# A change to a kernel

A Trainium2 kernel in Tile for eight cores. Each change is traced through the code before it is run; then its result is given, and at the end why.

## The inputs

From the reference program:

~~~python
kernel_name = 'mk_flamingo_gated_d1_seqx_r2_3557a7'
~~~

The reference program's inputs, by name, type and shape, before any split over the cores:

~~~text
x: bfloat16 [16, 512, 512]
ctx_1024: bfloat16 [16, 512, 512]
g_xattn: bfloat16 [1]
g_ffn: bfloat16 [1]
L0_xattn_Wq: bfloat16 [512, 1024]
L0_xattn_Wk: bfloat16 [512, 1024]
L0_xattn_Wv: bfloat16 [512, 1024]
L0_xattn_Wo: bfloat16 [1024, 512]
L0_ffn_W_r: bfloat16 [512, 512]
L0_ffn_W_k: bfloat16 [512, 512]
L0_ffn_W_v: bfloat16 [512, 512]
L0_ffn_mu_r: bfloat16 [512]
L0_ffn_mu_k: bfloat16 [512]
~~~

## The kernel

This version passes the check below.

~~~python
from concourse import mybir
import concourse.bass as bass
from concourse.libnrt import PhysicalAddress, get_dma_mask_from_physical, logical_to_physical_core_id
F32 = mybir.dt.float32
BF = mybir.dt.bfloat16
I32 = mybir.dt.int32
AF = mybir.ActivationFunctionType
ALU = mybir.AluOpType
B = 2
S = 512
D = 512
H = 16
NP = 8
VW = 66
EPS = 1e-5
CLAMP = 60.0
SUM_LO, SUM_HI = 1e-18, 1e25
def input_shard_spec():
    ax = ("core_a", "core_b", "hbm")
    return {"x": (ax, None, None), "ctx_1024": (ax, None, None)}
def kernel(tc, ins, outs):
    nc = tc.nc
    out = outs[0]
    x_d, c_d = ins["x"], ins["ctx_1024"]
    groups = [list(range(8))]
    with (
        tc.sbuf_pool(name="const", bufs=1) as cst,
        tc.sbuf_pool(name="work", bufs=2) as wk,
        tc.sbuf_pool(name="recv", bufs=1) as rp,
        tc.psum_pool(name="ps_s", bufs=2) as ps_s,
        tc.psum_pool(name="ps_m", bufs=2) as ps_m,
        tc.psum_pool(name="ps_o", bufs=1) as ps_o,
        tc.psum_pool(name="ps_t", bufs=1) as ps_t,
    ):
        x_sb = [cst.tile([128, 4, D], BF, name=f"x{b}") for b in range(B)]
        c_sb = [wk.tile([128, 4, D], BF, name="raw", bufs=3) for b in range(B)]
        wq = cst.tile([128, 4, 1024], BF, name="wq")
        wk_ = cst.tile([128, 4, 1024], BF, name="wk_")
        wv = cst.tile([128, 4, 1024], BF, name="wv")
        wo = cst.tile([128, 8, D], BF, name="wo")
        wfrT = cst.tile([128, 4, 4, 128], BF, name="wfrT")
        wfkT = cst.tile([128, 4, 4, 128], BF, name="wfkT")
        wfvT = cst.tile([128, 4, 4, 128], BF, name="wfvT")
        def load_act(dst, src, b, lo=0, hi=4):
            nc.sync.dma_start(out=dst[:, lo:hi, :],
                              in_=src[b].rearrange("(t p) d -> p t d", p=128)[:, lo:hi, :])
        def load_w(dst, name, lo=None, hi=None):
            src = ins[name].rearrange("(c p) n -> p c n", p=128)
            if lo is None:
                nc.sync.dma_start(out=dst[:], in_=src)
            else:
                nc.sync.dma_start(out=dst[:, :, lo:hi], in_=src[:, :, lo:hi])
        load_act(c_sb[0], c_d, 0, 0, 2)
        load_act(c_sb[0], c_d, 0, 2, 4)
        load_w(wk_, "L0_xattn_Wk", 0, 256)
        load_act(x_sb[0], x_d, 0)
        load_w(wk_, "L0_xattn_Wk", 256, 512)
        load_w(wq, "L0_xattn_Wq", 0, 512)
        load_w(wv, "L0_xattn_Wv", 0, 512)
        load_w(wk_, "L0_xattn_Wk", 512, 1024)
        load_w(wq, "L0_xattn_Wq", 512, 1024)
        load_w(wv, "L0_xattn_Wv", 512, 1024)
        mu = cst.tile([128, 2, 4], BF, name="mu")
        g_raw = cst.tile([128, 2], BF, name="g_raw")
        wfk = wk.tile([128, 4, D], BF, name="raw", bufs=3)
        load_w(wfk, "L0_ffn_W_k")
        load_act(c_sb[1], c_d, 1)
        load_act(x_sb[1], x_d, 1)
        load_w(wo, "L0_xattn_Wo")
        nc.sync.dma_start(out=mu[:, 0, :], in_=ins["L0_ffn_mu_r"].rearrange("(c p) -> p c", p=128))
        nc.sync.dma_start(out=mu[:, 1, :], in_=ins["L0_ffn_mu_k"].rearrange("(c p) -> p c", p=128))
        nc.sync.dma_start(out=g_raw[:, 0:1], in_=ins["g_xattn"][:].partition_broadcast(128))
        nc.sync.dma_start(out=g_raw[:, 1:2], in_=ins["g_ffn"][:].partition_broadcast(128))
        wfr = wk.tile([128, 4, D], BF, name="raw", bufs=3)
        load_w(wfr, "L0_ffn_W_r")
        wfv = wk.tile([128, 4, D], BF, name="raw", bufs=3)
        load_w(wfv, "L0_ffn_W_v")
        ident = cst.tile([128, 128], BF, name="ident")
        nc.gpsimd.memset(ident[:], 1.0)
        nc.gpsimd.affine_select(ident[:], ident[:], [[-1, 128]], ALU.is_equal, 0.0,
                                base=0, channel_multiplier=1)
        power = cst.tile([128, 4], F32, name="power")
        nc.gpsimd.memset(power[:], -0.5)
        vaug = [cst.tile([128, 4, H, VW], BF, name=f"vaug{b}") for b in range(B)]
        nc.gpsimd.memset(vaug[0][:, :, :, 64:66], 1.0)
        band = cst.tile([128, 2, 384], BF, name="band")
        nc.gpsimd.memset(band[:], 8.0 * CLAMP)
        for lo, sgn in ((0, -1), (256, 1)):
            blk = band[:, :, lo:lo + 128]
            nc.gpsimd.affine_select(blk, blk, [[0, 2], [sgn, 128]], ALU.is_ge, -16384.0,
                                    base=0, channel_multiplier=-sgn)
        nc.gpsimd.memset(vaug[1][:, :, :, 64:66], 1.0)
        every = [rp.tile([128, 7, D], BF, name=f"every{i}") for i in range(3)]
        every += [rp.tile([128, 7, D // 2], BF, name=f"half{i}") for i in range(2)]
        for e in every:
            nc.gpsimd.memset(e[:].rearrange("p r d -> p (r d)").bitcast(F32), 0.0)
        ones = cst.tile([128, 128], BF, name="ones")
        nc.gpsimd.memset(ones[:], 1.0)
        flags = cst.tile([128, 8, 4], F32, name="flags")
        flag = cst.tile([128, 1], I32, name="flag")
        mub = cst.tile([128, 2, 4, 128], BF, name="mub")
        gt = cst.tile([128, 2], F32, name="gt")
        mu32 = cst.tile([128, 4], F32, name="mu32")
        rcs = cst.tile([128, 32, 4], F32, name="rcs")
        def small_consts():
            nc.scalar.activation(gt[:], g_raw[:], AF.Tanh)
            nc.gpsimd.tensor_scalar(gt[:, 1:2], gt[:, 1:2], 0.5, None, ALU.mult)
            for p in range(3, NP):
                nc.gpsimd.tensor_scalar(wo[:, p, :], wo[:, p, :], gt[:, 0:1], None, ALU.mult)
            nc.gpsimd.tensor_copy(mu32[:], mu[:, 0, :])
            nc.gpsimd.tensor_copy(mub[:], mu[:].unsqueeze(3).to_broadcast([128, 2, 4, 128]))
        def gate_ops():
            for p in range(3):
                yield nc.vector.tensor_scalar(wo[:, p, :], wo[:, p, :], gt[:, 0:1], None, ALU.mult)
        def rstd_ops(var, n, res):
            h = wk.tile([128, n], F32, name=f"nv{n}", bufs=3)
            y = wk.tile([128, n], F32, name=f"ny{n}", bufs=4)
            res.append(y)
            nc.gpsimd.tensor_scalar(h[:], var, EPS, None, ALU.add)
            yield nc.gpsimd.tensor_tensor(y[:], h[:], power[:, 0:n], ALU.pow)
        def transpose_block(dst, src, on_act=False, wide=False):
            if wide:
                pt = ps_m.tile([128, 512], F32, name="pm")[:].bitcast(BF)
            else:
                pt = ps_t.tile([128, 512], BF, name="pt")
            for c in range(4):
                nc.tensor.transpose(pt[:, c * 128:(c + 1) * 128], src[:, c * 128:(c + 1) * 128], ident[:])
            res = pt[:, 0:512].rearrange("p (c t) -> p c t", c=4)
            if on_act:
                nc.scalar.activation(dst, res, AF.Copy)
            else:
                nc.vector.tensor_copy(dst, res)
        def stats(mv, src):
            st = wk.tile([128, 6], F32, name="st")
            nc.vector.bn_stats(st[:], src)
            nc.vector.bn_aggr(mv, st[:])
        cT = [None] * B
        xnT = [None] * B
        def flip_many(dst, srcs, pt, act, scale=None):
            for k, src in enumerate(srcs):
                for c in range(4):
                    o = k * 512 + c * 128
                    nc.tensor.transpose(pt[:, o:o + 128], src[:, c * 128:(c + 1) * 128], ident[:])
            n = len(srcs)
            res = pt.rearrange("p (t c q) -> p t c q", t=n, c=4)
            if act:
                nc.scalar.activation(dst[:, 0:act], res[:, 0:act], AF.Copy, scale=1.0 if scale is None else scale)
            if act < n:
                nc.vector.tensor_copy(dst[:, act:n], res[:, act:n])
        def flip_pair(dst, srcs, act, scale=None):
            pt = ps_m.tile([128, 512], F32, name="pm")[:].bitcast(BF)
            flip_many(dst, srcs, pt, act, scale)
        def prep_c(b, t):
            if cT[b] is None:
                cT[b] = wk.tile([128, 4, 4, 128], BF, name="cT")
            flip_pair(cT[b][:, t:t + 2], [c_sb[b][:, t + k, :] for k in range(2)], 2)
        mv4 = {}
        def prep_x_ops(b, t, g=2):
            mv = wk.tile([128, g, 2], F32, name=f"mv{g}", bufs=2)
            sts = []
            for k in range(g):
                st = wk.tile([128, 6], F32, name="st", bufs=4)
                yield nc.vector.bn_stats(st[:], x_sb[b][:, t + k, :])
                sts.append(st)
            for k in range(g):
                yield nc.vector.bn_aggr(mv[:, k, :], sts[k][:])
            res = []
            for k in range(0, g, 2):
                mvs[b, t + k] = (mv[:, k:k + 2, :], res, k)
            yield from rstd_ops(mv[:, :, 1], g, res)
        mvs = {}
        def norm_x_ops(b, t):
            mv, (rs,), o = mvs[b, t]
            xn = wk.tile([128, 2, D], BF, name="xn2")
            mvs[b, t] = xn
            for k in range(2):
                yield nc.vector.tensor_scalar(xn[:, k, :], x_sb[b][:, t + k, :], mv[:, k, 0:1], rs[:, o + k:o + k + 1],
                                              ALU.subtract, ALU.mult)
        def prep_x(b, t, act=1):
            if xnT[b] is None:
                xnT[b] = wk.tile([128, 4, 4, 128], BF, name="xnT")
            xn = mvs.pop((b, t))
            flip_pair(xnT[b][:, t:t + 2], [xn[:, k, :] for k in range(2)], act)
        def transpose_weight(raw, dst, t, scale=None, act=2):
            flip_pair(dst[:, t:t + 2], [raw[:, t + k, :] for k in range(2)], act, scale)
        def proj_v(b, t, n):
            pm = ps_m.tile([128, 512], F32, name="pm")
            for c in range(4):
                nc.tensor.matmul(pm[:], lhsT=cT[b][:, t, c, :],
                                 rhs=wv[:, c, n * 512:(n + 1) * 512], start=c == 0, stop=c == 3)
            nc.scalar.activation(vaug[b][:, t, n * 8:(n + 1) * 8, 0:64],
                                 pm[:].rearrange("p (h d) -> p h d", h=8), AF.Copy)
        kT, qT = {}, {}
        def proj(dst, nm, w, src, b, p):
            pm = ps_m.tile([128, 512], F32, name="pm")
            for c in range(4):
                nc.tensor.matmul(pm[:].rearrange("p (t q) -> p t q", t=4), lhsT=w[:, c, p * 128:(p + 1) * 128],
                                 rhs=src[b][:, :, c, :],
                                 start=c == 0, stop=c == 3)
            t = wk.tile([128, S], BF, name=nm, bufs=12)
            nc.scalar.activation(t[:], pm[:], AF.Copy)
            dst[b, p] = t
        def proj_k(b, p):
            proj(kT, "kT", wk_, cT, b, p)
        def proj_q(b, p):
            proj(qT, "qT", wq, xnT, b, p)
        def kblocks(i):
            return [j for j in (i - 1, i, i + 1) if 0 <= j < 4]
        def scores(b, i, p):
            js = kblocks(i)
            w = 128 * len(js)
            k, q = kT[b, p], qT[b, p]
            sp = ps_s.tile([128, 2, 512], F32, name="sp")
            for n, j in enumerate(js):
                for h in range(2):
                    nc.tensor.matmul(sp[:, h, n * 128:(n + 1) * 128],
                                     lhsT=k[64 * h:64 * h + 64, j * 128:(j + 1) * 128],
                                     rhs=q[64 * h:64 * h + 64, i * 128:(i + 1) * 128], start=True, stop=True)
            return sp
        def clamp(b, i, p, sp):
            w = 128 * len(kblocks(i))
            sc = wk.tile([128, 2, 384], F32, name="sc", bufs=3)
            off = 128 if i == 0 else 0
            nc.vector.scalar_tensor_tensor(sc[:, :, 0:w], sp[:, :, 0:w], -8.0 * CLAMP,
                                           band[:, :, off:off + w], ALU.max, ALU.min)
            return sc
        def expo(b, i, p, sc):
            w = 128 * len(kblocks(i))
            PT = wk.tile([128, 2, 384], BF, name="PT", bufs=4)
            nc.scalar.activation(PT[:, :, 0:w], sc[:, :, 0:w], AF.Exp, scale=0.125)
            return PT
        ons, pos, ots = {}, {}, {}
        def attend(b, i, p, PT):
            js = kblocks(i)
            r = b * 4 + i
            if p == 0:
                ons[r] = wk.tile([128, 1024], BF, name="on", bufs=2)
            if p % 2 == 0:
                pos[r] = ps_o.tile([128, 4, 65], F32, name="po")
            po = pos[r]
            for h in range(2):
                for n, j in enumerate(js):
                    nc.tensor.matmul(po[:, 2 * (p % 2) + h, :], lhsT=PT[:, h, n * 128:(n + 1) * 128],
                                     rhs=vaug[b][:, j, 2 * p + h, 0:65],
                                     start=n == 0, stop=n == len(js) - 1)
        def recip(b, i, p):
            r = b * 4 + i
            nc.vector.reciprocal(rcs[:, r * 4 + p // 2, :].unsqueeze(2), pos[r][:, :, 64:65])
        def scale(b, i, p):
            r = b * 4 + i
            g = p // 2
            rc = rcs[:, r * 4 + g, :].unsqueeze(2)
            nc.vector.tensor_tensor(ons[r][:, g * 256:(g + 1) * 256].rearrange("p (h d) -> p h d", h=4),
                                    pos[r][:, :, 0:64], rc.to_broadcast([128, 4, 64]), ALU.mult)
        def flip_on(r, half):
            if half == 0:
                ots[r] = wk.tile([128, 8, 128], BF, name="ot", bufs=2)
            transpose_block(ots[r][:, 4 * half:4 * half + 4, :], ons[r][:, 512 * half:512 * half + 512], on_act=True)
        x1s = {}
        x2T = {}
        mixed, kss, sgs = {}, {}, {}
        def out_proj(b, t, part=(0, 8)):
            r = b * 4 + t
            if part[0] == 0:
                pms[r] = ps_m.tile([128, 512], F32, name="pm")
            for p in range(*part):
                nc.tensor.matmul(pms[r][:], lhsT=ots[r][:, p, :], rhs=wo[:, p, :],
                                 start=p == 0, stop=p == NP - 1)
        pms, xns = {}, {}
        def norm2_ops(b, t):
            r = b * 4 + t
            x1 = wk.tile([128, D], F32, name="x1", bufs=3)
            x1s[r] = x1
            yield nc.vector.tensor_tensor(x1[:], pms.pop(r)[:], x_sb[b][:, t, :], ALU.add)
            st = wk.tile([128, 6], F32, name="st", bufs=4)
            yield nc.vector.bn_stats(st[:], x1[:])
            mv = wk.tile([128, 2], F32, name="mv1", bufs=4)
            yield nc.vector.bn_aggr(mv[:], st[:])
            res = []
            yield from rstd_ops(mv[:, 1:2], 1, res)
            xn = wk.tile([128, D], BF, name="xn", bufs=2)
            xns[r] = xn
            yield nc.vector.tensor_scalar(xn[:], x1[:], mv[:, 0:1], res[0][:], ALU.subtract, ALU.mult)
        def turn(b, t):
            r = b * 4 + t
            x2 = wk.tile([128, 4, 130], BF, name="x2T", bufs=2)
            if t == 0:
                nc.gpsimd.memset(x2[:, :, 0:2], 0.0)
            else:
                nc.vector.tensor_copy(x2[:, :, 0:2], x2T[r - 1][:, :, 128:130])
            transpose_block(x2[:, :, 2:130], xns.pop(r)[:], on_act=True, wide=r >= 4)
            x2T[r] = x2
        def mix_ops(b, t):
            r = b * 4 + t
            cur = x2T[r][:, :, 2:130]
            prv = x2T[r][:, :, 1:129]
            df = wk.tile([128, 4, 128], BF, name="df", bufs=2)
            yield nc.vector.tensor_tensor(df[:], cur, prv, ALU.subtract)
            xr = wk.tile([128, 4, 128], BF, name="xr", bufs=2)
            xk = wk.tile([128, 4, 128], BF, name="xk", bufs=2)
            if r >= 5:
                yield nc.vector.tensor_tensor(xk[:], df[:], mub[:, 1], ALU.mult)
                yield nc.vector.tensor_tensor(xk[:], xk[:], prv, ALU.add)
            else:
                nc.gpsimd.tensor_tensor(xk[:], df[:], mub[:, 1], ALU.mult)
                nc.gpsimd.tensor_tensor(xk[:], xk[:], prv, ALU.add)
            nc.gpsimd.tensor_tensor(xr[:], df[:], mub[:, 0], ALU.mult)
            nc.gpsimd.tensor_tensor(xr[:], xr[:], prv, ALU.add)
            mixed[r] = (xr, xk)
        def ffn_k(b, t):
            xr, xk = mixed[b * 4 + t]
            pk = ps_m.tile([128, 512], F32, name="pm")
            for n in range(4):
                for c in range(4):
                    nc.tensor.matmul(pk[:, n * 128:(n + 1) * 128], lhsT=wfkT[:, n, c, :],
                                     rhs=xk[:, c, :], start=c == 0, stop=c == 3)
            ks = wk.tile([128, 512], BF, name="ks")
            ka = wk.tile([128, 512], F32, name="ka", bufs=1)
            nc.scalar.activation(ka[:], pk[:], AF.Relu)
            nc.scalar.activation(ks[:], ka[:], AF.Square)
            kss[b * 4 + t] = ks
        def ffn_r(b, t):
            xr, xk = mixed[b * 4 + t]
            pr = ps_m.tile([128, 512], F32, name="pm")
            for c in range(4):
                nc.tensor.matmul(pr[:].rearrange("p (t q) -> p t q", t=4), lhsT=xr[:, c, :], rhs=wfrT[:, :, c, :],
                                 start=c == 0, stop=c == 3)
            sg = wk.tile([128, D], F32, name="sg")
            nc.scalar.activation(sg[:], pr[:], AF.Tanh, scale=0.5)
            sgs[b * 4 + t] = sg
        def ffn_v(b, t):
            ks = kss.pop(b * 4 + t)
            pv = ps_m.tile([128, 512], F32, name="pm")
            for c in range(4):
                nc.tensor.matmul(pv[:].rearrange("p (t q) -> p t q", t=4), lhsT=ks[:, c * 128:(c + 1) * 128],
                                 rhs=wfvT[:, :, c, :], start=c == 0, stop=c == 3)
            pms[b * 4 + t] = pv
        def finish_ops(b, t):
            sg, pv = sgs.pop(b * 4 + t), pms.pop(b * 4 + t)
            x1 = x1s[b * 4 + t]
            if t < 3:
                yield nc.vector.scalar_tensor_tensor(sg[:], sg[:], 1.0, pv[:], ALU.add, ALU.mult)
                y = wk.tile([128, D], BF, name="y")
                ys[b * 4 + t] = y
                yield nc.gpsimd.tensor_tensor(y[:], sg[:], x1[:], ALU.add)
                return
            y = wk.tile([128, D], BF, name="y")
            ys[b * 4 + t] = y
            eng = nc.vector if b else nc.gpsimd
            for h in range(2):
                cols = slice(h * 256, h * 256 + 256)
                yield nc.vector.scalar_tensor_tensor(sg[:, cols], sg[:, cols], 1.0, pv[:, cols], ALU.add, ALU.mult)
                yield eng.tensor_tensor(y[:, cols], sg[:, cols], x1[:, cols], ALU.add)
        ys = {}
        outv = out.rearrange("(r b) s d -> b s r d", r=8)
        def gather(cc, b, t, y):
            rows = slice(t * 128, (t + 1) * 128)
            parts = [(t, 0, D)] if t < 3 else [(3, 0, 256), (4, 256, 512)]
            if t == 3:
                nc.scalar.dma_start(out=outv[b, rows, 0, :], in_=y[:])
            for arm in tc.SwitchCoreId([mybir.EngineType.Pool, mybir.EngineType.SP], n=256):
                first = arm.logical - arm.logical % 8
                phys = [logical_to_physical_core_id(first + r, arm.node_id_4, trn_type="TRN2") for r in range(8)]
                masks = [get_dma_mask_from_physical(p, phys[0]) for p in phys]
                r = arm.logical % 8
                if r:
                    to = PhysicalAddress.from_phys(phys[0])
                    for n, lo, hi in parts:
                        cc.remote_dma(every[n][:, r - 1, :], y[:, lo:hi], remote_sem=cc.sems[n], pid=to.pnc,
                                      routing_id=to.rid, dma_engine_mask=masks[r])
                else:
                    if t == 0:
                        cc.wait_entry_barrier(synchronizes=[e[:] for e in every])
                    inc = sum(bin(m).count("1") for m in masks[1:])
                    for n, lo, hi in parts:
                        cc.wait_inc(cc.sems[n], inc, acquire=[every[n][:]])
                    if t < 3:
                        nc.sync.dma_start(out=outv[b, rows, 0, :], in_=y[:])
                    for n, lo, hi in parts:
                        nc.sync.dma_start(out=outv[b, rows, 1:8, lo:hi], in_=every[n][:])
        mine = cst.tile([128, 4], F32, name="mine")
        def check_sums():
            ext = wk.tile([128, 2], F32, name="ext", bufs=1)
            sums = rcs[:].rearrange("p a b -> p (a b)")
            yield nc.vector.tensor_reduce(ext[:, 0:1], sums, mybir.AxisListType.X, ALU.max)
            yield nc.vector.tensor_reduce(ext[:, 1:2], sums, mybir.AxisListType.X, ALU.min)
            yield nc.vector.tensor_scalar(ext[:, 0:1], ext[:, 0:1], 1.0 / SUM_LO, None, ALU.is_gt)
            yield nc.vector.scalar_tensor_tensor(mine[:], ext[:, 1:2].to_broadcast([128, 4]), 1.0 / SUM_HI,
                                           ext[:, 0:1].to_broadcast([128, 4]), ALU.is_lt, ALU.add)
        def share_flag(cc):
            cc.remote_dma_broadcast_einops(flags[:], mine[:], remote_sem=cc.sems[5], repeat="R p f -> S p R f")
        def gathers():
            for b in range(B):
                yield
                shared = [e[:] for e in every] + ([flags[:]] if b else [])
                with tc.collective(replica_groups=groups, shared_outs=shared, sems=5 + b,
                                   stream=f"post{b}") as cc:
                    for t in range(4):
                        if t:
                            yield
                        if b and t == 1:
                            share_flag(cc)
                        gather(cc, b, t, ys.pop(b * 4 + t))
                        if b and t == 3:
                            cc.wait_inc(cc.sems[5], 16, acquire=[flags[:]])
            yield
        gath = gathers()
        next(gath)
        NU = 64
        units = [(r // 4, r % 4, p) for r in range(8) for p in range(NP)]
        Z, M, ends = {}, {}, set()
        def put(where, n, *fs):
            where.setdefault(n, []).extend(fs)
        def micro(n, gen, plan):
            for k, count in enumerate(plan):
                put(M, n + k, *[lambda: next(gen, None)] * count)
        def warm(k):
            pt = ps_t.tile([128, 512], BF, name="pt")
            for _ in range(k):
                nc.tensor.transpose(pt[:, 0:128], ident[:], ident[:])
        last = {}
        def flip_half(dst, src, pt, act):
            for c in range(2):
                nc.tensor.transpose(pt[:, c * 128:(c + 1) * 128], src[:, c * 128:(c + 1) * 128], ident[:])
            res = pt[:, 0:256].rearrange("p (c t) -> p c t", c=2)
            if act:
                nc.scalar.activation(dst, res, AF.Copy)
            else:
                nc.vector.tensor_copy(dst, res)
        def last_out(lo, hi):
            for p in range(lo, hi):
                nc.tensor.matmul(x1s[7], lhsT=ots[7][:, p, :], rhs=wo[:, p, :], start=False, stop=p == NP - 1)
        def last_rounds():
            u, v = units[62:64]
            turn(1, 2)
            x1 = x1s[7] = ps_s.tile([128, 2, 512], F32, name="sp")[:, 0, :]
            spare = ps_s.tile([128, 2, 512], F32, name="sp")
            turned = spare[:, 0, :].bitcast(BF)
            ots[7] = wk.tile([128, 8, 128], BF, name="ot", bufs=2)
            flip_many(ots[7][:, 0:4, :].unsqueeze(1), [ons[7][:, 0:512]], spare[:, 1, 0:256].bitcast(BF), 1)
            nc.tensor.matmul(x1, lhsT=ident[:], rhs=x_sb[1][:, 3, :], start=True, stop=False)
            attend(*u, PTs.pop(u))
            attend(*v, PTs.pop(v))
            flip_half(ots[7][:, 4:6, :], ons[7][:, 512:768], ps_t.tile([128, 512], BF, name="pt"), True)
            mix6 = mix_ops(1, 2)
            next(mix6)
            recip(*v)
            scale(*v)
            next(mix6)
            last_out(0, 2)
            flip_half(ots[7][:, 6:8, :], ons[7][:, 768:1024], turned, False)
            last_out(2, 8)
            for _ in mix6:
                pass
            for _ in finish_ops(1, 1):
                pass
            ffn_k(1, 2)
            ffn_r(1, 2)
            x2 = wk.tile([128, 4, 130], BF, name="x2T", bufs=2)
            nc.vector.tensor_copy(x2[:, :, 0:2], x2T[6][:, :, 128:130])
            for _ in check_sums():
                pass
            st = wk.tile([128, 6], F32, name="st", bufs=4)
            nc.vector.bn_stats(st[:], x1)
            mv = wk.tile([128, 2], F32, name="mv1", bufs=4)
            nc.vector.bn_aggr(mv[:], st[:])
            res = []
            for _ in rstd_ops(mv[:, 1:2], 1, res):
                pass
            next(gath)
            xn = wk.tile([128, D], BF, name="xn", bufs=2)
            for h in range(2):
                cols = slice(h * 256, h * 256 + 256)
                nc.vector.tensor_scalar(xn[:, cols], x1[:, cols], mv[:, 0:1], res[0][:], ALU.subtract, ALU.mult)
            for h in range(2):
                flip_half(x2[:, 2 * h:2 * h + 2, 2:130], xn[:, h * 256:h * 256 + 256],
                          turned if h else ps_t.tile([128, 512], BF, name="pt"), False)
            ffn_v(1, 2)
            df = wk.tile([128, 4, 128], BF, name="df", bufs=2)
            xr = wk.tile([128, 4, 128], BF, name="xr", bufs=2)
            xk = wk.tile([128, 4, 128], BF, name="xk", bufs=2)
            halves = [slice(0, 2), slice(2, 4)]
            prvs = [x2[:, cs, 1:129] for cs in halves]
            for cs, prv in zip(halves, prvs):
                nc.vector.tensor_tensor(df[:, cs], x2[:, cs, 2:130], prv, ALU.subtract)
            for cs in halves:
                nc.vector.tensor_tensor(xk[:, cs], df[:, cs], mub[:, 1, cs], ALU.mult)
            for cs, prv in zip(halves, prvs):
                nc.vector.tensor_tensor(xk[:, cs], xk[:, cs], prv, ALU.add)
            for c in range(4):
                nc.scalar.activation(xr[:, c], df[:, c], AF.Copy, scale=mu32[:, c:c + 1])
            sg, x1b = sgs.pop(6), x1s[6]
            y = ys[6] = wk.tile([128, D], BF, name="y")
            nc.vector.scalar_tensor_tensor(sg[:], sg[:], 1.0, pms.pop(6)[:], ALU.add, ALU.mult)
            nc.gpsimd.tensor_tensor(y[:, 0:256], sg[:, 0:256], x1b[:, 0:256], ALU.add)
            nc.vector.tensor_tensor(xr[:], xr[:], x2[:, :, 1:129], ALU.add)
            nc.vector.tensor_tensor(y[:, 256:512], sg[:, 256:512], x1b[:, 256:512], ALU.add)
            next(gath)
            ks = wk.tile([128, 512], BF, name="ks")
            ka = wk.tile([128, 512], F32, name="ka", bufs=1)
            for h, pk in enumerate((ps_m.tile([128, 512], F32, name="pm"), spare[:, 1, :])):
                cols = slice(h * 256, h * 256 + 256)
                for n in range(2):
                    for c in range(4):
                        nc.tensor.matmul(pk[:, n * 128:(n + 1) * 128], lhsT=wfkT[:, 2 * h + n, c, :],
                                         rhs=xk[:, c, :], start=c == 0, stop=c == 3)
                nc.scalar.activation(ka[:, cols], pk[:, 0:256], AF.Relu)
            for h in range(2):
                cols = slice(h * 256, h * 256 + 256)
                nc.vector.tensor_tensor(ks[:, cols], ka[:, cols], ka[:, cols], ALU.mult)
            sg = wk.tile([128, D], F32, name="sg")
            parts = [slice(0, 256), slice(256, 512)]
            for h, cols in enumerate(parts):
                pr = ps_m.tile([128, 512], F32, name="pm")[:, 0:256]
                for c in range(4):
                    nc.tensor.matmul(pr.rearrange("p (t q) -> p t q", t=2), lhsT=xr[:, c, :],
                                     rhs=wfrT[:, 2 * h:2 * h + 2, c, :], start=c == 0, stop=c == 3)
                nc.scalar.activation(sg[:, cols], pr, AF.Tanh, scale=0.5)
            y = ys[7] = wk.tile([128, D], BF, name="y")
            pvs = [ps_m.tile([128, 512], F32, name="pm")[:, 0:256], spare[:, 0, 0:256]]
            for h, pv in enumerate(pvs):
                for c in range(4):
                    nc.tensor.matmul(pv.rearrange("p (t q) -> p t q", t=2), lhsT=ks[:, c * 128:(c + 1) * 128],
                                     rhs=wfvT[:, 2 * h:2 * h + 2, c, :], start=c == 0, stop=c == 3)
            for cols, pv in zip(parts, pvs):
                nc.vector.scalar_tensor_tensor(sg[:, cols], sg[:, cols], 1.0, pv, ALU.add, ALU.mult)
                nc.vector.tensor_tensor(y[:, cols], sg[:, cols], x1[:, cols], ALU.add)
            next(gath)
        L = lambda f, *a: (lambda: f(*a))
        K, Q, V = (lambda b, p: L(proj_k, b, p)), (lambda b, p: L(proj_q, b, p)), (lambda b, t, h: L(proj_v, b, t, h))
        W = lambda raw, dst, t, act=2: L(transpose_weight, raw, dst, t, gt[:, 1:2] if raw is wfv else None, act)
        plan = {
            0: (Q(0, 2), Q(0, 3), K(0, 4), Q(0, 4)),
            1: (K(0, 5), Q(0, 5), V(0, 0, 1)),
            2: (K(0, 6), Q(0, 6), K(0, 7), Q(0, 7)),
            3: (V(0, 1, 1), V(0, 2, 0), L(prep_c, 1, 0), L(prep_c, 1, 2), small_consts),
            4: (V(0, 2, 1), L(prep_x, 1, 0, 0), L(prep_x, 1, 2, 2), W(wfk, wfkT, 0)),
            5: (W(wfk, wfkT, 2, 0), K(1, 0)),
            6: (V(0, 3, 0), W(wfr, wfrT, 0, 0)),
            7: (V(0, 3, 1), W(wfr, wfrT, 2, 0), K(1, 1)),
            8: (W(wfv, wfvT, 0), Q(1, 0), Q(1, 1), W(wfv, wfvT, 2)),
            9: (K(1, 2), Q(1, 2)),
            10: (K(1, 3), Q(1, 3)),
            12: (K(1, 4), Q(1, 4)),
            13: (K(1, 5), Q(1, 5), V(1, 0, 0)),
            14: (V(1, 1, 0),),
            15: (K(1, 6),),
            16: (Q(1, 6), K(1, 7)),
            17: (Q(1, 7), V(1, 0, 1)),
            18: (V(1, 1, 1),),
            19: (V(1, 2, 0),),
            20: (V(1, 2, 1),),
            23: (V(1, 3, 0),),
            24: (V(1, 3, 1),),
        }
        for d, work in plan.items():
            put(Z, d, *work)
        micro(1, prep_x_ops(1, 0), (12,))
        micro(2, norm_x_ops(1, 0), (2,))
        micro(2, prep_x_ops(1, 2), (12,))
        micro(3, norm_x_ops(1, 2), (2,))
        micro(5, gate_ops(), (3,))
        for r in range(8):
            b, t = r // 4, r % 4
            n = 4 * r
            if r < 7:
                Z.setdefault(n + 3, []).insert(1, L(flip_on, r, 0))
            if r < 7:
                if r >= 5:
                    n -= 1
                put(Z, n + 5, L(flip_on, r, 1))
                put(Z, n + 6, L(out_proj, b, t))
                micro(n + 7, norm2_ops(b, t), (3, 2))
            if r < 6:
                Z.setdefault(n + 9, []).insert(0, L(turn, b, t))
                micro(n + 10, mix_ops(b, t), (4,))
                if r == 5:
                    put(Z, n + 11, lambda: None, L(ffn_k, b, t))
                    put(Z, n + 12, L(ffn_r, b, t), L(ffn_v, b, t))
                else:
                    Z.setdefault(n + 11, []).extend([L(ffn_k, b, t), L(ffn_r, b, t)])
                    put(Z, n + 12, L(ffn_v, b, t))
            if r < 5:
                micro(n + 13, finish_ops(b, t), (4 if t == 3 else 2,))
                ends.add(n + 13)
        E = mybir.EngineType
        with tc.manual_schedule(engines={E.PE, E.Activation, E.DVE, E.Pool}):
            warm(24)
            cT[0] = wk.tile([128, 4, 4, 128], BF, name="cT")
            for t in (0, 2):
                pt = ps_s.tile([128, 2, 512], F32, name="sp")[:, 0, :].bitcast(BF)
                flip_many(cT[0][:, t:t + 2], [c_sb[0][:, t + k, :] for k in range(2)], pt, 2 - t)
            for _ in prep_x_ops(0, 0, 4):
                pass
            for t in (0, 2):
                for _ in norm_x_ops(0, t):
                    pass
            for p in range(4):
                proj_k(0, p)
            proj_v(0, 0, 0)
            proj_v(0, 1, 0)
            prep_x(0, 0, 2)
            prep_x(0, 2, 0)
            proj_q(0, 0)
            proj_q(0, 1)
            PTs, ahead, late = {}, [], []
            for d in range(32):
                now = units[2 * d:2 * d + 2]
                prev = units[2 * d - 2:2 * d] if d else []
                sps = [ahead.pop() if ahead else scores(*now[0]), scores(*now[1])]
                todo = list(Z.get(d, ()))
                small = list(M.get(d, ()))
                def one():
                    if small:
                        small.pop(0)()
                scs = []
                for u, sp in zip(now, sps):
                    scs.append(clamp(*u, sp))
                    while late:
                        late.pop(0)()
                    one()
                if now:
                    PTs[now[0]] = expo(*now[0], scs[0])
                if todo:
                    todo.pop(0)()
                for u in prev:
                    attend(*u, PTs.pop(u))
                if prev:
                    recip(*prev[1])
                    one()
                    scale(*prev[1])
                while small and d < 20:
                    one()
                if now:
                    PTs[now[1]] = expo(*now[1], scs[1])
                for f in [lambda: None] + todo:
                    f()
                    if 19 < d < 31 and not ahead and units[2 * d + 2][0::2] in qT:
                        ahead.append(scores(*units[2 * d + 2]))
                late = small
                if d in ends or d == 31:
                    for f in late:
                        f()
                    late = []
                if d in ends:
                    next(gath)
            last_rounds()
        bad = wk.tile([128, 1], BF, name="bad", bufs=1)
        nc.vector.tensor_reduce(bad[:], flags[:], mybir.AxisListType.XY, ALU.max)
        cnt = ps_s.tile([128, 2, 512], F32, name="sp")
        nc.tensor.matmul(cnt[:, 0, 0:1], lhsT=ones[:], rhs=bad[:], start=True, stop=True)
        nc.vector.tensor_copy(flag[:], cnt[:, 0, 0:1])
        again = nc.values_load(flag[0:1, 0:1], min_val=0, max_val=256)
        def true_max_scores(b, i, p):
            js = kblocks(i)
            w = 128 * len(js)
            k, q = kT[b, p], qT[b, p]
            sp = ps_s.tile([128, 2, 512], F32, name="sp")
            for h in range(2):
                nc.tensor.matmul(sp[:, h, 0:w], lhsT=q[64 * h:64 * h + 64, i * 128:(i + 1) * 128],
                                 rhs=k[64 * h:64 * h + 64, js[0] * 128:js[0] * 128 + w], start=True, stop=True)
            sc = wk.tile([128, 2, 384], F32, name="sc", bufs=3)
            nc.vector.tensor_copy(sc[:, :, 0:w], sp[:, :, 0:w])
            for j, sgn in ((i - 1, 1), (i + 1, -1)):
                if 0 <= j < 4:
                    lo = 0 if j < i else w - 128
                    blk = sc[:, :, lo:lo + 128]
                    nc.gpsimd.affine_select(blk, blk, [[0, 2], [sgn, 128]], ALU.is_ge, -3e38,
                                            base=0, channel_multiplier=-sgn)
            mx = wk.tile([128, 2], F32, name="mx", bufs=1)
            nc.vector.tensor_reduce(mx[:], sc[:, :, 0:w], mybir.AxisListType.X, ALU.max)
            nc.vector.tensor_scalar(mx[:], mx[:], -0.125, None, ALU.mult)
            P = wk.tile([128, 2, 384], BF, name="PT", bufs=4)
            PT = wk.tile([128, 2, 384], BF, name="PT", bufs=4)
            for h in range(2):
                nc.scalar.activation(P[:, h, 0:w], sc[:, h, 0:w], AF.Exp, bias=mx[:, h:h + 1], scale=0.125)
                pt = ps_t.tile([128, 512], BF, name="pt")
                for n in range(len(js)):
                    nc.tensor.transpose(pt[:, n * 128:(n + 1) * 128], P[:, h, n * 128:(n + 1) * 128], ident[:])
                nc.vector.tensor_copy(PT[:, h, 0:w], pt[:, 0:w])
            return PT
        def drain(ops):
            for _ in ops:
                pass
        def all_again():
            for b in range(B):
                cT[b] = xnT[b] = None
                raw = wk.tile([128, 4, D], BF, name="raw", bufs=3)
                load_act(raw, c_d, b)
                c_sb[b] = raw
                for t in (0, 2):
                    prep_c(b, t)
                    drain(prep_x_ops(b, t))
                    drain(norm_x_ops(b, t))
                    prep_x(b, t)
                for p in range(NP):
                    proj_k(b, p)
                    proj_q(b, p)
                for t in range(4):
                    r = b * 4 + t
                    for p in range(NP):
                        attend(b, t, p, true_max_scores(b, t, p))
                        if p % 2:
                            recip(b, t, p)
                            scale(b, t, p)
                    flip_on(r, 0)
                    flip_on(r, 1)
                    out_proj(b, t)
                    drain(norm2_ops(b, t))
                    turn(b, t)
                    drain(mix_ops(b, t))
                    ffn_k(b, t)
                    ffn_r(b, t)
                    ffn_v(b, t)
                    drain(finish_ops(b, t))
                    y = ys.pop(r)
                    rows = slice(t * 128, (t + 1) * 128)
                    for half in range(2):
                        cols = slice(half * 256, half * 256 + 256)
                        part = wk.tile([128, 4, 128], BF, name="df", bufs=2)[:, 0:2, :].rearrange("p a b -> p (a b)")
                        nc.vector.tensor_copy(part, y[:, cols])
                        wide = wk.tile([128, 4, D], BF, name="raw", bufs=3)
                        got = wide[:].rearrange("p a d -> p (a d)").rearrange("p (r d) -> p r d", r=8)
                        with tc.collective(replica_groups=groups, shared_outs=[got], sems=1) as cc:
                            cc.remote_dma_broadcast_einops(got, part, remote_sem=cc.sems[0],
                                                           repeat="R p f -> S p R f")
                            cc.wait_inc(cc.sems[0], 16, acquire=[got])
                        nc.sync.dma_start(out=outv[b, rows, :, cols], in_=got)
        with tc.If(again > 0):
            all_again()
~~~

## The check

Each version is built for the chip and then run in the instruction-level simulator with its race detector on. The run must end, and the outputs must be finite and agree with the reference within bounds. A version can fail by a data race, a semaphore race, a deadlock, NaN or inf, wrong values, a read of memory that it has not written, or a refusal by the build. The simulator fills memory that was never written with NaN and refuses most reads of bytes that still belong to an earlier tile. Tile gives a tile its slot at its first write; tiles of one tag take their slots in the order in which the code first writes them, while other ready work may be reordered; a deadlock over slots is found when the kernel is built. The race detector takes semaphore waits and drains, with what follows from them, as order. Queue order serves between TensorE's matmuls and transposes, except in the row-tile case below; on another engine it does not order a compute instruction's write after an earlier compute instruction's read, whatever the distance. It also counts as data races, when nothing orders them, two engines on one PSUM bank and 32-partition quadrant, reads included; two matmuls from different row tiles of one tiling mode into one bank and quadrant; and two Pool instructions in which different Q7 cores both read or both write the same 16 partitions, the cores being counted from each operand's start partition. A wait on an engine's compute instruction covers its earlier compute instructions. Most reads of SBUF or PSUM bytes last written under another tensor's name are refused, padding included.

## Change 1, to the kernel above

~~~diff
--- before.py
+++ after.py
@@ -638,10 +638,8 @@
                     if 19 < d < 31 and not ahead and units[2 * d + 2][0::2] in qT:
                         ahead.append(scores(*units[2 * d + 2]))
                 late = small
-                if d in ends or d == 31:
-                    for f in late:
-                        f()
-                    late = []
+                while late and (d == 31 or d == 25 or (d in ends and (d - 13) // 4 not in ys)):
+                    late.pop(0)()
                 if d in ends:
                     next(gath)
             last_rounds()
~~~

### Trace

1. The single hunk replaces `if d in ends or d == 31: for f in late: f(); late = []` with `while late and (d == 31 or d == 25 or (d in ends and (d - 13) // 4 not in ys)): late.pop(0)()`. It alters when leftover micro operations of a trip are emitted. No tile shape, tag, semaphore or index expression inside an operation changes. The tags that may move are `df`, `xr`, `xk`, `xn`, `y` and `sg`, along with the Pool instructions around `next(gath)`.

2. Which trips are affected? `ends.add(n + 13)` with `n = 4 * r` for r = 0 to 4 gives {13, 17, 21, 25, 29}. Trips 25 and 31 are still drained unconditionally. That leaves 13, 17, 21 and 29.

3. What is left over at 13 and 17? `while small and d < 20: one()` empties `small`, so `late` is empty in both versions. At 21, M holds only `finish_ops(0, 2)`, two calls. `one()` runs after each clamp and once after `recip`, three times in all, so both calls are used. These three trips emit the same instructions as before.

4. Trip 25: M[25] has four calls of `finish_ops(0, 3)`; three are consumed and one remains, the last half of `y`. `ys[3]` is already set by the first call, so the ys test alone would skip it, but `d == 25` drains it before `next(gath)` sends y. The half-written y suspicion is closed by that term.

5. Trip 29: r = 4 puts two calls of `finish_ops(1, 0)` there first. For r = 5, n has been reduced to 19, so `micro(n + 10, mix_ops(b, t), (4,))` appends four calls. Six calls stand, and three are consumed: the `sg` product, the Pool add that sets `ys[4]`, and `df`. Three calls remain: the xk multiply, the xk add, and the call that emits two Pool `xr` operations and sets `mixed[5]`. Here `(29 - 13) // 4` is 4 and 4 is in `ys`, so the loop does not run. `next(gath)` then pops `ys[4]`, whose two writers have both been emitted. This y is complete.

6. Are the three carried calls lost? `late = small` keeps the list, and trip 30 does `while late: late.pop(0)()` after its first clamp, before its first `one()`. All three run there.

7. Does a reader come first? Z[30] is `(lambda: None, ffn_k(1, 1))`, and Z[31] holds `ffn_r` and `ffn_v`. The clamp loop precedes every `todo` call, so `mixed[5]` exists when `ffn_k` looks it up, and xk has been written. A KeyError or an unwritten read does not arise. M[30] is `norm2_ops(1, 2)` with three calls; the three `one()` calls of trip 30 take them after the late calls, and M[31] takes the other two.

8. Could tag order change? `df` of r = 5 is still written in trip 29. `xr` and `xk` of r = 5 are created on the second next, now in trip 30, still before `mix6` in `last_rounds`. With two buffers each, r = 5 takes the slots of r = 3, whose readers `ffn_k` and `ffn_r` stood in trip 23. `x2T` of r = 5 is read by these operations; `turn(1, 2)` takes the other slot, that of r = 4, and only reads columns 128:130 of r = 5. The tile allocated later in `last_rounds` takes the r = 5 slot, after all its readers in program order.

9. Could the manual order deadlock? DVE now runs clamp of unit 60 before the xk operations. That clamp needs scores of unit 60, issued on PE ahead of `ffn_k(1, 1)`, and an `sc` slot released by an earlier exponential. Neither depends on xk. PE meets `ffn_k` later and waits for DVE, which has no wait on it. No cycle forms.

10. On Pool, the two `xr` operations now follow the gather of b = 1, t = 0, including core 0's entry barrier or wait if placed there. Do other cores need core 0's xr first? Their sends need their own `y` of r = 4, finished by step 5. `xr` is consumed by `ffn_r` in trip 31, after it. Which engine runs `cc.wait_inc` is not printed, but either placement leaves no return edge. The mix of r = 1 likewise follows a gather.

11. Are the moved operations ordered? They touch df, xr, xk, x2T and mub through ordinary tile accesses, tracked for RAW and WAR; the outgoing DMA reads y, a different tile. All span 128 partitions, so Q7 cores match.

12. No fault was found. The riskiest move is `mixed[5]` landing in trip 30, closed by `while late: late.pop(0)()` in the clamp loop ahead of `ffn_k`. The forecast is a pass.

Verdict before the run: it passes the check (chance of passing: 95 in 100).

### Result

The version passed the check.

## Why change 1 passed

A near version read memory that it had not written, or went out of bounds:

~~~text
concourse.bass_interp.WorkerFailure: Worker process crashed during simulation: 2 (exit code 1), 3 (exit code 1), 4 (exit code 1), 5 (exit code 1), 6 (exit code 1), 7 (exit code 1), 8 (exit code 1)
Worker 2 raised RuntimeError: Attempt to read data for sbuf tensor y_2963 (id: 271) accessed memory that's potentially conflicting with
- y_1829 (line 343, id: 207)
(The other workers' errors are in this exception's `raised`, and on stderr.)
~~~

From that version to this one:

~~~diff
--- before.py
+++ after.py
@@ -639,5 +639,5 @@
                         ahead.append(scores(*units[2 * d + 2]))
                 late = small
-                while late and (d == 31 or (d in ends and (d - 13) // 4 not in ys)):
+                while late and (d == 31 or d == 25 or (d in ends and (d - 13) // 4 not in ys)):
                     late.pop(0)()
                 if d in ends:
~~~

The place closest to breaking is trip 25. `finish_ops(0, 3)` puts four calls in `M[25]`, and the trip's three `one()` calls leave one over: the Pool add that writes `y[:, 256:512]`. The first call already ran `ys[b * 4 + t] = y`, so `(d - 13) // 4 not in ys` is false there. Only `d == 25` makes the loop emit that add before `next(gath)` reads `y`.

The near version lacks exactly that term. Its last add slid into trip 26, after the gather's `in_=y[:]` and `y[:, lo:hi]` had been traced. The message shows `y_2963` read while part of its bytes still belonged to `y_1829`: likely the `y` of r = 3 in the slot of r = 1, since `y` has two buffers. The checker's rule that a read of an earlier tile's bytes is refused decides it.

The real difference from the original is trip 29. There `ys[4]` is set by the call that emits its single, complete add, and three `mix_ops(1, 1)` calls wait. `while late: late.pop(0)()` runs them after trip 30's first clamp, before `ffn_k(1, 1)` reads `mixed[5]`.

On a chip. No chip run of this version is shown, and a pass in the simulator leaves that open.

The trace in hindsight. Step 4 decided the case: four calls, three consumed, one left, drained by `d == 25`; the near run confirms it. Steps 5 to 7 recount correctly: six calls in trip 29, three left, all emitted in trip 30 ahead of `ffn_k`. One detail of step 5 is false: it gives the `y` of `ys[4]` two writers, but `finish_ops(1, 0)` writes that tile once, by the Pool add, and its other call writes `sg`. The conclusion that this `y` is complete stands. Step 12 names `mixed[5]` as the riskiest move, while the run shows the half-written `y` of trip 25 as the failure lying nearest. Step 10 left open which engine runs `cc.wait_inc`; by default it executes nothing and holds no engine itself, and later accesses to the acquired buffers wait. The pass settles the doubts over a slot deadlock in steps 8 and 9 for the build and simulator.

To carry over. When a drain of deferred writes is made conditional on a dictionary entry, check whether the entry is set before the tile's last write is emitted, and count the leftover calls at each send of that tile.
